# A change to a kernel

A Trainium2 kernel in raw Bass. Each change is traced through the code before it is run; then its result is given, and at the end why.

## The inputs

From the reference program:

~~~python
kernel_name = 'mk_cond_seq_d2_seqx_r4_4bc551'
~~~

The reference program's inputs, by name, type and shape:

~~~text
x: float32 [2, 1024, 288]
cond_1152: float32 [2, 288]
L0_cond_W_qkv: float32 [288, 864]
L0_cond_b_qkv: float32 [864]
L0_cond_W_proj: float32 [288, 288]
L0_cond_b_proj: float32 [288]
L0_cond_W_fc1: float32 [288, 1152]
L0_cond_b_fc1: float32 [1152]
L0_cond_W_fc2: float32 [1152, 288]
L0_cond_b_fc2: float32 [288]
L0_cond_W_ada: float32 [288, 1728]
L0_cond_b_ada: float32 [1728]
L1_cond_qkv_w: float32 [288, 864]
L1_cond_qkv_b: float32 [864]
L1_cond_proj_w: float32 [288, 288]
L1_cond_proj_b: float32 [288]
L1_cond_fc1_w: float32 [288, 1152]
L1_cond_fc1_b: float32 [1152]
L1_cond_fc2_w: float32 [1152, 288]
L1_cond_fc2_b: float32 [288]
L1_cond_ada_w: float32 [288, 1728]
L1_cond_ada_b: float32 [1728]
~~~

## The kernel

This version passes the check below. Parts that the changes do not touch are left out, as marked.

~~~python
from contextlib import ExitStack
import concourse.bass as bass
from concourse import mybir
F32 = mybir.dt.float32
F16 = mybir.dt.float16
BF16 = mybir.dt.bfloat16
ALU = mybir.AluOpType
ACT = mybir.ActivationFunctionType
AX = mybir.AxisListType
P = 128
B, L, C = 2, 1024, 288
H, D = 16, 18
FF = 4 * C
NT = B * L // P
TB = L // P
KB = 2
R = C - KB * P
EPS = 1e-6
HS, WS = 16.0, 64.0
UN = 1.0 / (HS * WS)
HG = 4
NG = B * H // HG
# ... lines 23 to 31 left out
def hidden_blocks_kernel(nc, x, cond, qkv_w, qkv_b, proj_w, proj_b, fc1_w, fc1_b, fc2_w, fc2_b,
                         ada_w, ada_b, identity, ones_rows, lo_rows, max_rows, zeros, out):
    gelus = [ACT.Gelu_apprx_tanh, ACT.Gelu]
    with ExitStack() as ctx:
# ... lines 36 to 138 left out
        w_high, w_masked = sem("w_high"), sem("w_masked")
# ... lines 140 to 154 left out
        max_mm, max_done, neg_done, split_done = (sem("max_mm"), sem("max_done"), sem("neg_done"),
                                                  sem("split_done"))
        parts_ready, max_turned, max_row = sem("parts_ready"), sem("max_turned"), sem("max_row")
        scores_ready, probs_ready, pv_done = sem("scores_ready"), sem("probs_ready"), sem("pv_done")
        o_copied, o_turned, recip_done, o_ready = (sem("o_copied"), sem("o_turned"), sem("recip_done"),
                                                   sem("o_ready"))
        proj_mm, proj_y, x_mid = sem("proj_mm"), sem("proj_y"), sem("x_mid")
        fc1_mm, g_ready, g_hi, g_split = sem("fc1_mm"), sem("g_ready"), sem("g_hi"), sem("g_split")
        fc2_mm, fc2_y, fc2_g, x_new = sem("fc2_mm"), sem("fc2_y"), sem("fc2_g"), sem("x_new")
        out_done = sem("out_done")
        N_CONST = 8
        CONSTS = 16 * 4
        FULL, MIXED = 1, 6
        def weight_jobs(l):
            jobs = []
            for w, b, dst, n, done in ((qkv_w[l], qkv_b[l], w_qkv, NW_QKV, (qkv_mm, NT * l)),
                                       (proj_w[l], proj_b[l], w_proj, C, (proj_mm, NT * l)),
                                       (fc1_w[l], fc1_b[l], w_fc1, NW_FC1, (fc1_mm, 4 * FT * l))):
                for k in range(KB):
                    jobs.append(([(slice(0, P), w[k * P:(k + 1) * P, :])], n, dst[:, k, :], dst[:, KB + k, :], done))
                src = [(slice(R * i, R * i + R), w[KB * P:C, :]) for i in range(3)]
                src += [(slice(3 * R + i, 3 * R + i + 1), b.rearrange("(a n) -> a n", a=1)) for i in range(2)]
                src += [(slice(3 * R + 2, P), zeros[0:R - 2, 0:n])]
                jobs.append((src, n, dst[:, 4, :], None, done))
            fc2_v = fc2_w[l].rearrange("(f p) n -> p f n", p=P)
            for f0, f1 in ((0, 4), (4, 8), (8, 9)):
                n = (f1 - f0) * C
                jobs.append(([(slice(0, P), fc2_v[:, f0:f1, :])], n,
                             w_fc2[:, 0, f0:f1, :].rearrange("p f n -> p (f n)"),
                             w_fc2[:, 1, f0:f1, :].rearrange("p f n -> p (f n)"), (fc2_mm, NT * l)))
            return jobs
# ... lines 186 to 198 stand in the diff
        def raw(l, i):
            if (l, i) in ACT_JOBS[1:QKV_JOBS]:
                return stacks[:].rearrange("p a m h n -> p (a m h n)").bitcast(F32)[:, NW_QKV * (i - 1):NW_QKV * i]
            return w_raw[:, 0:JOBS[l][i][1]]
        def loaded(l, i):
            if (l, i) in ACT_JOBS[0:QKV_JOBS]:
                return w_first[i], 16 * len(JOBS[l][i][0])
            jobs = (JOBS[0] + JOBS[1])[QKV_JOBS:NJ * l + i + 1]
            return w_in, 16 * sum(len(job[0]) for job in jobs)
        def scaled(l, i):
            return sum(2 + (JOBS[a][b][3] is None) for a, b in ACT_JOBS[0:ACT_JOBS.index((l, i)) + 1])
        SLOTS = 2 * KT
        FIRST_SIDE, END_SIDE, M_SLOT = 1, SLOTS - 2, SLOTS - 2
        side = []
        for j in range(HG):
            for i in range(2 * TB):
                if i in (4, 8) and j + 1 < HG:
                    side.append(("T", i // 4 - 1, j + 1))
                side.append(("S", j, i // 2, i % 2))
        cut = [len(side) * n // (END_SIDE - FIRST_SIDE) for n in range(END_SIDE - FIRST_SIDE + 1)]
        def slot_side(n):
            if n == 0:
                return [("T", 0, 0), ("T", 1, 0)], [], []
            if n == M_SLOT:
                return [], [], [("M",)]
            if n > M_SLOT:
                return [], [], []
            steps = side[cut[n - FIRST_SIDE]:cut[n - FIRST_SIDE + 1]]
            between, after = (len(steps) + 1) // 3, len(steps) // 3
            before = len(steps) - between - after
            return steps[:before], steps[before:before + between], steps[before + between:]
# ... lines 230 to 244 left out
        def attended(l, t):
            if l and (not isinstance(t, int) or t >= TB):
# ... lines 247 to 250 left out
        def _(sp):
            def load_ada(l):
                if l:
                    sp.wait_ge(part_step, 2 * PSTEPS * NG * l)
                sp.dma_start(ada_w_sb, ada_w[l].rearrange("(k p) n -> p k n", p=96)).then_inc(ada_in, 16)
                sp.dma_start(ada_b_sb, ada_b[l].rearrange("(a n) -> a n", a=1).to_broadcast([P, 6 * C])
                             ).then_inc(ada_in, 16)
            with nc.allow_non_contiguous_dma(reason="576 numbers"):
                for b in range(B):
                    sp.dma_start(cond_t[:].rearrange("p (k b) -> p k b", b=B)[:, :, b],
                                 cond[b].rearrange("(k p) -> p k", p=96)).then_inc(cond_in, 16)
            sp.dma_start(ident[:], identity).then_inc(const_in, 16)
            sp.dma_start(ones_raw[:], ones_rows).then_inc(const_in, 16)
            sp.dma_start(max_raw[:], max_rows).then_inc(const_in, 16)
            sp.dma_start(lo_row[:], lo_rows).then_inc(const_in, 16)
            load_ada(0)
            x_v = x.rearrange("b (t p) n -> p (b t) n", p=P)
            for q in range(4):
                sp.dma_start(x_sb[:, 4 * q:4 * q + 4, :], x_v[:, 4 * q:4 * q + 4, :]).then_inc(x_in, 16)
            def load_weights(l, lo, hi):
                for i in range(lo, hi):
                    if NJ * l + i >= QKV_JOBS:
                        sp.wait_ge(w_ready, NJ * l + i)
                    for rows, src in JOBS[l][i][0]:
                        dst = raw(l, i)[rows, :]
                        if len(src.shape) == 3:
                            dst = dst.rearrange("p (f n) -> p f n", n=C)
                        sp.dma_start(dst, src).then_inc(loaded(l, i)[0], 16)
            load_weights(0, 0, 1)
            sp.dma_start(fc2_bias[:], fc2_b[0].rearrange("(a n) -> a n", a=1).to_broadcast([P, C])
                         ).then_inc(fc2_bias_in, 16)
            load_weights(0, 1, NJ)
            load_ada(1)
            load_weights(1, 0, QKV_JOBS)
            load_weights(1, QKV_JOBS, QKV_JOBS + 1)
            sp.wait_ge(fc2_y, NT)
            sp.dma_start(fc2_bias[:], fc2_b[1].rearrange("(a n) -> a n", a=1).to_broadcast([P, C])
                         ).then_inc(fc2_bias_in, 16)
            load_weights(1, QKV_JOBS + 1, NJ)
            for b in range(B):
                for t in range(TB):
                    sp.wait_ge(head_o, TB * b + t + 1)
                    sp.dma_start(turned_out[b, :, t * P:(t + 1) * P, :].rearrange("h p d -> p h d"),
                                 v_sb[:, TB * b + t, :, 0:D]).then_inc(o_stored, 16)
                    if b:
                        sp.wait_ge(o_stored, 16 * (TB * b + t + 1))
                        rows = turned_out[b].rearrange("(T e) (a r) d -> e a T (r d)", e=2, r=H)
                        for e in range(2):
                            p0, n = P // 2 * e + P // H * t, P // H
                            sp.dma_start(qk_sb[p0:p0 + n, 0:TB, 0:C], rows[e, n * t:n * (t + 1)]
                                         ).then_inc(o_loaded_1, 16)
                if b == 0:
                    sp.wait_ge(o_stored, 16 * TB)
                    rows = turned_out[b].rearrange("h (a r) d -> (h a) (r d)", r=H).rearrange(
                        "(t p) (h d) -> p t h d", p=P, h=H)
                    for t in range(TB):
                        sp.dma_start(v_sb[:, t, :, 0:D], rows[:, t]).then_inc(o_loaded, 16)
            o_v = out.rearrange("b (t p) n -> p (b t) n", p=P)
            for c in range(4):
                sp.wait_ge(x_new, NT + 4 * c + 4)
                sp.dma_start(o_v[:, 4 * c:4 * c + 4, :], x_sb[:, 4 * c:4 * c + 4, :]).then_inc(out_done, 16)
            sp.wait_ge(out_done, 64)
        @block.gpsimd
        def _(pool):
            steps = [0]
            def chain(ins):
                steps[0] += 1
                ins.then_inc(w_step, 1)
# ... lines 319 to 328 stand in the diff
                        chain(nc.gpsimd.tensor_scalar(w_mask[:, 0:n], dst_hi, lo_row[:, 0:1], None, ALU.mult))
                        last = nc.gpsimd.tensor_tensor(dst_hi, w_raw[:, 0:n], w_mask[:, 0:n], ALU.subtract)
                    else:
                        last = nc.gpsimd.tensor_tensor(dst_lo, w_raw[:, 0:n], dst_hi, ALU.subtract)
                    last.then_inc(w_ready, 1)
            def finish_weights(l, i):
                _, n, dst_hi, dst_lo, _ = JOBS[l][i]
                pool.wait_ge(w_scaled, scaled(l, i))
                if dst_lo is None:
                    last = nc.gpsimd.tensor_tensor(dst_hi, raw(l, i), w_mask[:, 0:n], ALU.subtract)
                else:
                    last = nc.gpsimd.tensor_tensor(dst_lo, raw(l, i), dst_hi, ALU.subtract)
                last.then_inc(w_ready, 1)
            def head_step(s, u):
                if not isinstance(s, int) or 0 <= s - 6 < NT:
                    t = s - 6
                    pool.wait_ge(ev_mult, t + 1)
                    for i in range(2):
                        low = ev_low[:, H // 4 * C * i:H // 4 * C * (i + 1)]
                        nc.gpsimd.tensor_tensor(low, low, ev_high[i], ALU.add).then_inc(ev_paired, 1)
                t = s - 3
                if not isinstance(s, int) or 0 <= t < NT:
                    pool.wait_ge(qk_ready, NT + t + 1)
                    if not isinstance(s, int) or t > 1:
                        pool.wait_ge(qk_summed, t - 1)
                if not isinstance(s, int) or 2 <= s < NT:
                    pool.wait_ge(hi_ready[0], NT + s + 1)
                    nc.gpsimd.tensor_tensor(hs[u][:, 1, :], hn[u], hs[u][:, 0, :], ALU.subtract
                                            ).then_inc(lo_ready[0], 1)
                if not isinstance(s, int) or 0 <= t < NT:
                    multiply_slices(nc.gpsimd, t, qk_single[1 - u], D - POOLED, D, SINGLES - POOLED)
                    if not isinstance(s, int) or t > 0:
# ... lines 361 to 369 left out
            def cut_parts(src, m, order, n):
                st = stage[:, m].rearrange("p t h s -> p (t h) s")
                src4 = src.rearrange("p t (h d) -> p t h d", d=D)
# ... lines 373 to 376 left out
                first = [order.index(i) for i in (1, 2, 3)]
# ... lines 378 to 389 left out
                last = nc.gpsimd.tensor_tensor(at(first[2]), rs, at(first[1]), ALU.subtract)
                for part in range(PARTS):
# ... lines 392 to 395 left out
                    for lo, hi in pieces:
                        zeros_in = zero_col[:].unsqueeze(1).to_broadcast([P, TB * HG, hi - lo])
                        last = nc.gpsimd.tensor_tensor(at(part, lo, hi), at(f, lo, hi), zeros_in, ALU.add)
                last.then_inc(part_step, 1)
            def add_projection(l, t):
# ... lines 401 to 403 left out
                if l and isinstance(t, int) and t > 1:
# ... lines 405 to 415 left out
                    cut_parts(qk_sb[:, TB * u:TB * (u + 1), cols], m, order, 2 * n + m)
                if first_round:
                    pool.wait_ge(v_ready, NT * l + TB * (u + 1))
                else:
                    pool.wait_ge(pv_done, SLOTS * (n - 1))
                nc.gpsimd.tensor_tensor(v_group[:, u, :, :, 0:D + 1],
                                        v_sb[:, TB * u:TB * (u + 1), bass.ds(p * HG, HG), :],
                                        zero_col[:].unsqueeze(1).unsqueeze(1).to_broadcast([P, TB, HG, D + 1]),
                                        ALU.add).then_inc(vg_ready, 1)
            chain(nc.gpsimd.memset(power[:], -0.5))
            chain(nc.gpsimd.memset(zero_col[:], 0.0))
            pool.wait_ge(const_in, CONSTS)
            pool.wait_ge(stat_ready, NT)
            nc.gpsimd.tensor_tensor(rstd[:].unsqueeze(2), mean_var[:, :, 1:2],
                                    power[:].unsqueeze(1).to_broadcast([P, NT, 1]), ALU.pow).then_inc(rstd_ready, NT)
            for i in range(QKV_JOBS):
                finish_weights(0, i)
            for l in range(2):
                if l == 0:
                    for u in range(2):
                        group_parts(l, 0, u, True)
                    with pool.Fori(1, HG) as p:
                        for u in range(2):
                            group_parts(l, p, u, False)
                    split_weights(0, QKV_JOBS, FC1_JOBS)
                else:
                    for s in range(NT + LAG + 1):
                        if s == FIRST:
                            with pool.Fori(FIRST // 2, LAST // 2) as i:
                                for u in range(2):
                                    head_step(2 * i + u, u)
# ... lines 447 to 454 stand in the diff
                stats = 2 * NT * l + NT
                first = 2
                if l == 0:
                    add_projection(0, 0)
                    add_projection(0, 1)
                else:
                    first = TB - 3
                with pool.Fori(first, NT) as t:
                    add_projection(l, t)
                    invert(t - 2, stats + t - 2)
                for t in (NT - 2, NT - 1):
                    invert(t, stats + t)
                def add_mlp(t):
                    n = NT * l + t
                    pool.wait_ge(fc2_y, n + 1)
                    nc.gpsimd.tensor_tensor(y_sb[:, t % 2, :], y_sb[:, t % 2, :], ada[:, t // TB, 5, :],
                                            ALU.mult).then_inc(fc2_g, 1)
                    pool.wait_ge(fc2_g, n + 1)
                    nc.gpsimd.tensor_tensor(x_sb[:, t, :], x_sb[:, t, :], y_sb[:, t % 2, :],
                                            ALU.add).then_inc(x_new, 1)
                add_mlp(0)
                with pool.Fori(1, NT) as t:
                    add_mlp(t)
                    if l == 0:
                        invert(t - 1, stats + NT + t - 1)
                if l == 0:
                    invert(NT - 1, stats + 2 * NT - 1)
        @block.vector
        def _(dve):
            dve.wait_ge(const_in, CONSTS)
            nc.vector.tensor_copy(ident16[:], ident[:])
# ... lines 486 to 525 left out
            def scale_ada(l):
                src = ada_next if l else ada
                dve.wait_ge(ada_sum, 4 * B * (l + 1))
                nc.vector.tensor_scalar(ada[:, :, 0:4:3, :], src[:, :, 0:4:3, :], HS, None, ALU.mult)
                last = nc.vector.tensor_scalar(ada[:, :, 1:5:3, :], src[:, :, 1:5:3, :], 1.0, HS,
                                               ALU.add, ALU.mult)
                if l:
                    last = nc.vector.tensor_copy(ada[:, :, 2, :], src[:, :, 2, :])
                last.then_inc(ada_ready, 1)
# ... lines 535 to 557 left out
                nc.vector.tensor_tensor(at[:, :, :, 2], rest, at[:, :, :, 1], ALU.subtract
                                        ).then_inc(parts_ready, 1)
            def place_maxima(g, par, bk):
                dve.wait_ge(max_turned, g + 1)
                for j in range(HG):
                    nc.vector.tensor_copy(stacks[MR:MR + MROWS, par, 1, j, :],
                                          bank16(bk, BF16)[MR:MR + MROWS, :]).then_inc(max_row, 1)
            def normalise_o(g, p, u, c, bk):
                o = bank(bk).rearrange("p (k d) -> p k d", d=VW)
                dve.wait_ge(o_turned, QC * g + c + 1)
                nc.vector.reciprocal(o_recip[:, c].unsqueeze(2), o[:, :, D:D + 1]).then_inc(recip_done, 1)
                dve.wait_ge(recip_done, QC * g + c + 1)
                t0, n = TB * u + TB // QC * c, TB // QC
                nc.vector.tensor_tensor(
                    v_sb[:, t0:t0 + n, bass.ds(p * HG, HG), 0:D],
                    o[:, :, 0:D].rearrange("p (t h) d -> p t h d", h=HG),
                    o_recip[:, c].rearrange("p (t h) -> p t h", h=HG).unsqueeze(3).to_broadcast([P, n, HG, D]),
                    ALU.mult).then_inc(o_ready, 1)
            def side_slot(g, par, n, bk, done):
                for step in steps_of(n):
                    if step[0] == "T" and step[1:] in BY_DVE:
                        _, m, j = step
                        dve.wait_ge(stack_turned, NT_STEPS * g + TURNS.index((m, j)) + 1)
                        nc.vector.tensor_copy(stacks[0:SK, par, m, j, :], bank16(side_bank(bk), BF16)[0:SK, :]
                                              ).then_inc(stack_by_dve, 1)
                    elif step[0] == "S":
                        reduce_scores(g, done, side_bank(bk))
                        done += 1
                        if done == NS_STEPS:
                            split_maxima(g)
                    elif step[0] == "M":
# ... lines 589 to 605 stand in the diff
            def attention_half(l, p, u, bk, with_side, first):
# ... lines 607 to 614 stand in the diff
                    if n == O_SLOTS[1] and not first:
                        normalise_o(g - 1, p if u else p - 1, 1 - u, 1, side_bank(bk))
                        bk += 1
                    if with_side:
                        bk, done = side_slot(g + 1, 1 - u, n, bk, done)
                return bk
            def attention():
                bk, done = 0, 0
                for n in range(SLOTS):
                    bk, done = side_slot(0, 0, n, bk, done)
                bk = attention_half(0, 0, 0, bk, True, True)
                attention_half(0, 0, 1, bk, True, False)
                with dve.Fori(1, HG - 1) as p:
                    bk = attention_half(0, p, 0, 0, True, False)
                    attention_half(0, p, 1, bk, True, False)
                bk = attention_half(0, HG - 1, 0, 0, True, False)
                bk = attention_half(0, HG - 1, 1, bk, False, False)
                normalise_o(NG - 1, HG - 1, 1, 1, side_bank(bk))
            def take_projection(l, t, u, peeled):
                n = NT * l + t
                dve.wait_ge(proj_mm, n + 1)
                if not peeled:
                    dve.wait_ge(x_mid, n - 1)
                nc.vector.scalar_tensor_tensor(y_sb[:, u, :], bank(2 + u)[:, 0:C], UN, ada[:, t // TB, 2, :],
                                               ALU.mult, ALU.mult).then_inc(proj_y, 1)
            def proj_low(l, t, u):
                dve.wait_ge(hi_ready[1], NT * l + t + 1)
                nc.vector.scalar_tensor_tensor(hs[u][:, 1, :].rearrange("p (h d) -> p h d", d=D),
                                               attended(l, t), HS,
                                               hs[u][:, 0, :].rearrange("p (h d) -> p h d", d=D),
                                               ALU.mult, ALU.subtract).then_inc(lo_ready[1], 1)
            def proj_step(l, s, u):
                def inside(lag):
                    return not isinstance(s, int) or 0 <= s - lag < NT
# ... lines 649 to 656 left out
                if inside(3):
                    take_projection(l, s - 3, 1 - u, isinstance(s, int) and s - 3 < 2)
                elif inside(5):
                    nc.vector.memset(carrier[:], 0.0)
                if inside(5):
                    nc.vector.bn_aggr(mv[:, 0, :], bn[:, 0, :]).then_inc(stat_agg, 1)
                    dve.wait_ge(stat_agg, n + 1)
                    nc.vector.tensor_tensor(mean_var[:, s - 5, :], mv[:, 0, :], eps_pair[:], ALU.add
                                            ).then_inc(stat_ready, 1)
            def mlp_normalise(l, t, i):
                normalise(2, t, i % 2, NT * l + t, 2 * NT * l + NT + t, t // TB, 3)
            def mlp_chunk(l, c, last):
                for f in range(FT):
                    n = FT * (4 * l + c) + f
                    if not last and f % 2 == 0:
                        i = f // 2
                        if i:
                            low_part(2, i - 1, NT * l + 4 * (c + 1) + i - 1)
                        if i < 4:
                            mlp_normalise(l, 4 * (c + 1) + i, i)
                    dve.wait_ge(g_hi, n + 1)
                    nc.vector.scalar_tensor_tensor(gs[:, f, 1, :], g_sb[f % 2], HS, gs[:, f, 0, :],
                                                   ALU.mult, ALU.subtract).then_inc(g_split, 1)
                if last and l == 0:
                    scale_ada(1)
                    for t in range(2):
                        normalise(0, t, t, NT + t, 2 * NT + t, 0, 0)
                    for t in range(2):
                        low_part(0, t, NT + t)
                for i in range(4 + 2):
                    if i < 4:
                        n = NT * l + 4 * c + i
                        dve.wait_ge(fc2_mm, n + 1)
                        if i > 1 or l or not isinstance(c, int) or c:
# ... lines 691 to 699 stand in the diff
                        statistics(t, 2 * NT * (l + 1) + t)
            def multiply_qk(t, u):
                if not isinstance(t, int) or t:
                    dve.wait_ge(qk_paired, t)
                dve.wait_ge(qk_ready, NT + t + 1)
                multiply_slices(nc.vector, t, qk_prod, 0, 2 * PAIRS)
                if not isinstance(t, int) or t > 1:
                    dve.wait_ge(qk_summed, t - 1)
                multiply_slices(nc.vector, t, qk_single[u], 2 * PAIRS, D - POOLED).then_inc(qk_mult, 1)
            def subtract_maxima(t):
                sums = bank(6)[:, 0:H * H].rearrange("p (h k) -> p h k", h=H)
                dve.wait_ge(qk_summed, t + 1)
                nc.vector.tensor_reduce(head_max, sums, AX.X, ALU.max).then_inc(head_top, 1)
                if not isinstance(t, int) or t:
                    dve.wait_ge(head_exp, t)
                dve.wait_ge(head_top, t + 1)
                nc.vector.tensor_tensor(head_s, sums, head_max.unsqueeze(2).to_broadcast([P, H, H]),
                                        ALU.subtract).then_inc(head_sub, 1)
            def weigh_v(t, u):
                e = head_e[u].rearrange("p h k -> p k h")
                dve.wait_ge(v_ready, NT + t + 1)
                dve.wait_ge(head_exp, t + 1)
                nc.vector.tensor_reduce(head_sum[u], head_e[u], AX.X, ALU.add).then_inc(head_total, 1)
                def part(dst, k0, k1):
                    n = k1 - k0
                    return nc.vector.tensor_tensor(
                        dst.rearrange("p (k h d) -> p k h d", k=n, h=H),
                        e[:, k0:k1].unsqueeze(3).to_broadcast([P, n, H, D]),
                        v_sb[:, t, k0:k1, 0:D].unsqueeze(2).to_broadcast([P, n, H, D]), ALU.mult)
                if not isinstance(t, int) or t:
                    dve.wait_ge(ev_paired, 2 * t)
# ... lines 731 to 734 left out
                if not isinstance(t, int) or t:
# ... lines 736 to 743 left out
            def head_step(s, u):
                def inside(lag):
                    return not isinstance(s, int) or 0 <= s - lag < NT
                if inside(0) and (not isinstance(s, int) or s > 1):
# ... lines 748 to 760 left out
            dve.wait_ge(silu_ready, 1)
            spread_cond()
            dve.wait_ge(x_in, 16 * 4)
            for t in range(NT):
                nc.vector.bn_stats(bn_first[:, t, :], x_sb[:, t, :]).then_inc(stat_raw, 1)
            dve.wait_ge(stat_raw, NT)
            for t in range(NT):
                nc.vector.bn_aggr(mean_var[:, t, :], bn_first[:, t, :]).then_inc(stat_agg, 1)
            dve.wait_ge(stat_agg, NT)
            nc.vector.tensor_scalar(mean_var[:, :, 1:2], mean_var[:, :, 1:2], EPS, None, ALU.add
                                    ).then_inc(stat_ready, NT)
            add_ada_bias(0)
            scale_ada(0)
            for l in range(2):
                if l == 0:
                    for t in range(2):
                        qkv_tile(l, t, t)
                    with dve.Fori(1, TB) as i:
                        for u in range(2):
                            qkv_tile(l, 2 * i + u, u)
                    attention()
                    dve.wait_ge(part_step, 2 * PSTEPS * NG)
                    spread_cond()
                else:
                    dve.wait_ge(x_new, NT)
                    nc.vector.tensor_copy(ada[:, :, 5, :], ada_next[:, :, 5, :]).then_inc(gate_moved, 1)
                    dve.wait_ge(gate_moved, 1)
                    for s in range(FIRST):
                        head_step(s, s % 2)
                    with dve.Fori(FIRST // 2, LAST // 2) as i:
                        for u in range(2):
# ... lines 792 to 797 stand in the diff
                            proj_step(1, n, n % 2)
                    dve.wait_ge(o_loaded_1, 32 * TB)
                if l == 0:
                    for t in range(6):
                        proj_step(l, t, t % 2)
                with dve.Fori(TB // 2 if l else 3, TB - 2) as i:
                    for u in range(2):
                        proj_step(l, 2 * i + u, u)
                for t in range(NT - 4, NT + 5):
                    proj_step(l, t, t % 2)
                    i = t - (NT - 4)
                    if 1 < i < 6:
                        low_part(2, i - 2, NT * l + i - 2)
                    if i < 4:
                        mlp_normalise(l, i, i)
                dve.wait_ge(fc2_bias_in, 16 * (l + 1))
# ... lines 814 to 820 stand in the diff
        @block.scalar
        def _(act):
            act.wait_ge(cond_in, 16 * B)
# ... lines 824 to 837 stand in the diff
                    chain(nc.scalar.activation(w_mask[:, 0:n], dst_hi, ACT.Copy, scale=lo_row[:, 0:1]))
            def head_step(s, u):
                def inside(lag):
                    return not isinstance(s, int) or 0 <= s - lag < NT
                if isinstance(s, int) and s < 2:
                    if s == 0:
                        high_part(0, 0, NT, 2)
                        high_part(0, 1, NT + 1, 2)
                elif inside(0):
                    high_part(0, u, NT + s, 2)
                if inside(2):
                    take_qkv(1, s - 2, u)
                if inside(0):
                    take_hT(0, u, NT + s, hT[u])
                if inside(4):
                    t = s - 4
                    if not isinstance(s, int) or t > 1:
                        act.wait_ge(ev_mult, t - 1)
                    act.wait_ge(head_sub, t + 1)
                    nc.scalar.activation(head_e[u].rearrange("p h k -> p (h k)"),
                                         head_s.rearrange("p h k -> p (h k)"), ACT.Exp).then_inc(head_exp, 1)
            act.wait_ge(const_in, CONSTS)
            for i in range(QKV_JOBS):
                scale_weights(0, i)
            def high_part(ph, i, n, gap):
                act.wait_ge(h_ready[ph], n + 1)
                if gap:
                    act.wait_ge(turned[ph], n + 1 - gap)
                nc.scalar.activation(parts_of(ph, i)[:, 0, :], hn[i % 2], ACT.Copy).then_inc(hi_ready[ph], 1)
            def take_hT(ph, u, n, dst):
                act.wait_ge(turned[ph], n + 1)
                nc.scalar.activation(dst, bank16(u, F16)[:, 0:5 * P].rearrange("p (k n) -> p k n", k=5),
                                     ACT.Copy).then_inc(hT_ready[ph], 1)
            def take_qkv(l, t, u):
                act.wait_ge(qkv_mm, NT * l + t + 1)
                if l and isinstance(t, int) and t == 0:
# ... lines 874 to 917 left out
            def attention_half(l, p, u, bk, with_side, first):
                g, k = NG * l + 2 * p + u, 0
                for n in range(SLOTS):
                    exponents(g, n, first and n < 2, first, isinstance(g, int) and g == 1)
# ... lines 922 to 938 left out
            def proj_step(l, s, u):
                if not isinstance(s, int) or s < NT:
                    if not isinstance(s, int) or l or s > 1:
# ... lines 942 to 944 left out
                if not isinstance(s, int) or s:
                    take_hT(1, 1 - u, NT * l + s - 1, hT[1 - u])
            def mlp_chunk(l, c, last):
                t1 = 4 * (c + 1)
                for f in range(FT):
                    n = FT * (4 * l + c) + f
                    act.wait_ge(fc1_mm, n + 1)
                    if l or not isinstance(c, int) or c or f > 1:
                        act.wait_ge(g_split, n if f == 0 else n - 1)
                    nc.scalar.activation(g_sb[f % 2], bank(2 + f % 2), gelus[l], scale=UN).then_inc(g_ready, 1)
                    if f == 0 and (l or not isinstance(c, int) or c):
                        act.wait_ge(fc2_mm, NT * l + 4 * c)
                    act.wait_ge(g_ready, n + 1)
                    nc.scalar.activation(gs[:, f, 0, :], g_sb[f % 2], ACT.Copy, scale=HS).then_inc(g_hi, 1)
                    if not last and f % 2 == 1:
                        high_part(2, f // 2, NT * l + t1 + f // 2, 4)
                if not last:
                    for i in range(4):
                        take_hT(2, MLP_BANKS[i], NT * l + t1 + i, h2T[:, :, P * i:P * (i + 1)])
            for l in range(2):
                if l == 0:
                    for t in range(2):
                        qkv_tile(l, t, t, True)
                    with act.Fori(1, TB) as i:
                        for u in range(2):
                            qkv_tile(l, 2 * i + u, u, False)
                    for u in range(2):
                        take_qkv(l, NT - 2 + u, u)
                    attention()
                    act.wait_ge(o_ready, QC * NG)
                else:
                    for s in range(NT + LAG + 1):
                        if s == FIRST:
                            with act.Fori(FIRST // 2, LAST // 2) as i:
                                for u in range(2):
                                    head_step(2 * i + u, u)
# ... lines 981 to 988 stand in the diff
                            proj_step(1, n, n % 2)
                    act.wait_ge(o_loaded_1, 32 * TB)
                if l == 0:
                    for t in range(2):
                        proj_step(l, t, t)
                with act.Fori(TB // 2 if l else 1, TB - 2) as i:
                    for u in range(2):
                        proj_step(l, 2 * i + u, u)
                for i in range(6):
                    if i < 5:
                        proj_step(l, NT - 4 + i, i % 2)
                    if 0 < i < 5:
                        high_part(2, i - 1, NT * l + i - 1, 4 if l else 0)
                    if i > 1:
                        take_hT(2, FIRST_BANKS[i - 2], NT * l + i - 2, h2T[:, :, P * (i - 2):P * (i - 1)])
                mlp_chunk(l, 0, False)
                with act.Fori(1, 3) as c:
                    mlp_chunk(l, c, False)
                mlp_chunk(l, 3, True)
        @block.tensor
        def _(pe):
            def turn(ph, u, n, first, parts=None, banks=2):
                pe.wait_ge(lo_ready[ph], n + 1)
                if not first:
                    pe.wait_ge(hT_ready[ph], n + 1 - banks)
                at = bank16(u, F16)
                both = parts or hs[u]
                for s in range(2):
                    for k in range(KB):
                        blk = KB * s + k
                        nc.tensor.transpose(at[:, blk * P:(blk + 1) * P], both[:, s, k * P:(k + 1) * P], ident16[:])
# ... lines 1020 to 1035 left out
            def head_step(s, u):
                def inside(lag):
                    return not isinstance(s, int) or 0 <= s - lag < NT
                if inside(2):
                    qkv_mms(1, s - 2, u, isinstance(s, int) and s - 2 < 2)
                if inside(6):
                    t = s - 6
                    if not isinstance(s, int) or t:
# ... lines 1044 to 1050 left out
                if inside(0):
                    turn(0, u, NT + s, isinstance(s, int) and s < 2)
                if inside(3):
                    t = s - 3
                    if not isinstance(s, int) or t:
# ... lines 1056 to 1063 left out
            def stack_taken(g, m, j):
                mine = [turn for turn in TURNS if (turn in BY_DVE) == ((m, j) in BY_DVE)]
                return (stack_by_dve if (m, j) in BY_DVE else stack_by_act), len(mine) * g + mine.index((m, j)) + 1
            def side_step(g, par, step, count, bk, freed):
                sem_freed, value = freed
                pe.wait_ge(sem_freed, value)
                if step[0] == "T":
                    _, m, j = step
                    k = count["T"]
# ... lines 1073 to 1078 left out
                    count["T"] += 1
                    return stack_taken(g, m, j)
                if step[0] == "S":
                    _, j, t, half = step
                    k = count["S"]
# ... lines 1084 to 1090 left out
                    count["S"] += 1
# ... lines 1092 to 1129 left out
            def attention_half(l, p, u, bk, recent, with_side, last, first):
                g, count = NG * l + 2 * p + u, {"T": 0, "S": 0}
                def side(steps, bk):
                    for step in steps:
                        freed = side_step(g + 1, 1 - u, step, count, side_bank(bk), recent.pop(0))
# ... lines 1135 to 1137 left out
                for n in range(SLOTS):
# ... lines 1139 to 1152 left out
                    else:
                        if not last:
                            scores(g + 1, 1 - u, 0, 0, False)
                        weigh(g, u, n, first)
                        if not last:
                            scores(g + 1, 1 - u, 0, 1, False)
                return bk
            def attention():
                bk, count = 0, {"T": 0, "S": 0}
                recent = [(hT_ready[0], NT - 1), (hT_ready[0], NT), (ada_sum, 4 * B)]
                for n in range(SLOTS):
                    for step in steps_of(n):
                        recent.append(side_step(0, 0, step, count, side_bank(bk), recent.pop(0)))
# ... lines 1166 to 1191 left out
            def proj_step(l, s, u):
                if not isinstance(s, int) or s > 1:
                    proj_mms(l, s - 2, u, isinstance(s, int) and s < 4)
                turn(1, u, NT * l + s, isinstance(s, int) and s < 2)
            def mlp_chunk(l, c, last):
                pe.wait_ge(hT_ready[2], NT * l + 4 * (c + 1))
                for f in range(FT):
                    n = FT * (4 * l + c) + f
                    if l or not isinstance(c, int) or c or f > 1:
# ... lines 1201 to 1205 left out
                if not last:
# ... lines 1207 to 1209 left out
                for i in range(4):
                    n = NT * l + 4 * c + i
                    if l or not isinstance(c, int) or c or i > 1:
# ... lines 1213 to 1235 left out
            for l in range(2):
                if l:
                    pe.wait_ge(fc2_y, NT * l)
                if l == 0:
# ... lines 1240 to 1242 left out
                    pe.wait_ge(w_ready, QKV_JOBS)
# ... lines 1244 to 1254 left out
                else:
                    pe.wait_ge(w_ready, NJ + QKV_JOBS)
# ... lines 1257 to 1261 left out
                    for s in range(LAST, NT + LAG + 1):
                        head_step(s, s % 2)
                        for n in early_proj(s):
                            if n == 0:
                                pe.wait_ge(w_ready, NJ + PROJ_JOBS)
                            proj_step(1, n, n % 2)
                if l == 0:
                    pe.wait_ge(w_ready, PROJ_JOBS)
# ... lines 1270 to 1283 left out
                pe.wait_ge(w_ready, NJ * (l + 1))
# ... lines 1285 to 1325 left out
~~~

## The check

Each version is built for the chip and then run in the instruction-level simulator with its race detector on. The run must end, and the outputs must be finite and agree with the reference within bounds. A version can fail by a data race, a semaphore race, a deadlock, NaN or inf, wrong values, a read of memory that it has not written, or a refusal by the build. The simulator fills memory that was never written with NaN and refuses most reads of bytes that still belong to an earlier tile. The race detector takes semaphore waits and drains, with what follows from them, as order. Queue order serves between TensorE's matmuls and transposes, except in the row-tile case below; on another engine it does not order a compute instruction's write after an earlier compute instruction's read, whatever the distance. It also counts as data races, when nothing orders them, two engines on one PSUM bank and 32-partition quadrant, reads included; two matmuls from different row tiles of one tiling mode into one bank and quadrant; and two Pool instructions in which different Q7 cores both read or both write the same 16 partitions, the cores being counted from each operand's start partition. A wait on an engine's compute instruction covers its earlier compute instructions. Most reads of SBUF or PSUM bytes last written under another tensor's name are refused, padding included.

## Change 1, to the kernel above

~~~diff
--- before.py
+++ after.py
@@ -186,13 +186,14 @@
         JOBS = [weight_jobs(l) for l in range(2)]
         NJ = len(JOBS[0])
         QKV_JOBS, PROJ_JOBS, FC1_JOBS = 3, 6, 9
-        ACT_JOBS = [(0, i) for i in range(QKV_JOBS)] + [(1, i) for i in range(QKV_JOBS, NJ)]
+        ACT_JOBS = [(0, i) for i in range(QKV_JOBS)]
         LAST_JOB_SLOTS = (2, 6, 10)
-        NEXT_JOBS_AT = (0, 2)
+        QKV_JOBS_AT = (0, 2)
+        PROJ_JOBS_AT = (1, 2, 3)
         LAG = 6
         FIRST, LAST = 8, NT
         PEELED = [n for n in range(NT + LAG + 1) if n < FIRST or n >= LAST]
-        JOB_AT = {PEELED[i + 1]: QKV_JOBS + i for i in range(NJ - QKV_JOBS)}
+        JOB_AT = {NT + 1 + i: PROJ_JOBS + i for i in range(NJ - PROJ_JOBS)}
         def early_proj(s):
             first = NT + 2
             return (2 * (s - first), 2 * (s - first) + 1) if first <= s < first + TB // 2 else ()
@@ -319,10 +320,8 @@
                 pool.wait_ge(w_step, steps[0])
             def split_weights(l, first, end):
                 for i in range(first, end):
-                    src, n, dst_hi, dst_lo, (done, count) = JOBS[l][i]
+                    _, n, dst_hi, dst_lo, _ = JOBS[l][i]
                     pool.wait_ge(*loaded(l, i))
-                    if l:
-                        pool.wait_ge(done, count)
                     chain(nc.gpsimd.tensor_scalar(w_raw[:, 0:n], w_raw[:, 0:n], WS, None, ALU.mult))
                     chain(nc.gpsimd.tensor_copy(dst_hi, w_raw[:, 0:n]))
                     if dst_lo is None:
@@ -447,8 +446,6 @@
                         if s not in PEELED:
                             continue
                         head_step(s, s % 2)
-                        if s in JOB_AT:
-                            finish_weights(1, JOB_AT[s])
                         for n in early_proj(s - 1):
                             if n > 2:
                                 add_projection(1, n - 3)
@@ -589,17 +586,20 @@
                         place_maxima(g, par, side_bank(bk))
                     bk += 1
                 return bk, done
-            def split_weights(l, i, k):
+            jobs_done = {"high": 0, "masked": 0}
+            def split_weights(l, i):
                 src, n, dst_hi, dst_lo, (done, count) = JOBS[l][i]
                 dve.wait_ge(*loaded(l, i))
                 if l:
                     dve.wait_ge(done, count)
                 nc.vector.tensor_scalar(dst_hi, raw(l, i), WS, None, ALU.mult).then_inc(w_high, 1)
-                dve.wait_ge(w_high, k + 1)
+                jobs_done["high"] += 1
+                dve.wait_ge(w_high, jobs_done["high"])
                 if dst_lo is None:
                     nc.vector.tensor_scalar(w_mask[:, 0:n], dst_hi, lo_row[:, 0:1], None, ALU.mult
                                             ).then_inc(w_masked, 1)
-                    dve.wait_ge(w_masked, 1)
+                    jobs_done["masked"] += 1
+                    dve.wait_ge(w_masked, jobs_done["masked"])
                     dst_lo, dst_hi = dst_hi, w_mask[:, 0:n]
                 nc.vector.scalar_tensor_tensor(dst_lo, raw(l, i), WS, dst_hi, ALU.mult, ALU.subtract
                                                ).then_inc(w_ready, 1)
@@ -607,8 +607,7 @@
                 g, done = NG * l + 2 * p + u, 0
                 for n in range(SLOTS):
                     if not with_side and n in LAST_JOB_SLOTS:
-                        k = LAST_JOB_SLOTS.index(n)
-                        split_weights(0, FC1_JOBS + k, k)
+                        split_weights(0, FC1_JOBS + LAST_JOB_SLOTS.index(n))
                     if n == O_SLOTS[0]:
                         normalise_o(g, p, u, 0, side_bank(bk))
                         bk += 1
@@ -691,9 +690,10 @@
                             dve.wait_ge(x_new, n - 1)
                         nc.vector.scalar_tensor_tensor(y_sb[:, i % 2, :], bank(4 + i % 2)[:, 0:C], UN,
                                                        fc2_bias[:], ALU.mult, ALU.add).then_inc(fc2_y, 1)
-                    if l == 0 and isinstance(c, int) and c == 0 and i in NEXT_JOBS_AT:
-                        k = NEXT_JOBS_AT.index(i)
-                        split_weights(1, k, NJ - FC1_JOBS + k)
+                    if l == 0 and isinstance(c, int) and c == 0 and i in QKV_JOBS_AT:
+                        split_weights(1, QKV_JOBS_AT.index(i))
+                    if last and l == 0 and i in PROJ_JOBS_AT:
+                        split_weights(1, QKV_JOBS + PROJ_JOBS_AT.index(i))
                     if i > 1 and l == 0:
                         t = 4 * c + i - 2
                         dve.wait_ge(x_new, NT * l + t + 1)
@@ -792,6 +792,8 @@
                             head_step(2 * i + u, u)
                     for s in range(LAST, NT + LAG + 1):
                         head_step(s, s % 2)
+                        if s in JOB_AT:
+                            split_weights(1, JOB_AT[s])
                         for n in early_proj(s):
                             if n == 0:
                                 dve.wait_ge(o_loaded, 16 * TB)
@@ -814,7 +816,7 @@
                 mlp_chunk(l, 0, False)
                 if l == 0:
                     add_ada_bias(1)
-                    split_weights(1, 2, NJ - FC1_JOBS + 2)
+                    split_weights(1, len(QKV_JOBS_AT))
                 with dve.Fori(1, 3) as c:
                     mlp_chunk(l, c, False)
                 mlp_chunk(l, 3, True)
@@ -824,14 +826,12 @@
             nc.scalar.activation(silu_t[:], cond_t[:], ACT.Silu).then_inc(silu_ready, 1)
             steps = [0]
             def scale_weights(l, i):
-                src, n, dst_hi, dst_lo, (done, count) = JOBS[l][i]
+                _, n, dst_hi, dst_lo, _ = JOBS[l][i]
                 def chain(ins):
                     steps[0] += 1
                     ins.then_inc(w_scaled, 1)
                     act.wait_ge(w_scaled, steps[0])
                 act.wait_ge(*loaded(l, i))
-                if l:
-                    act.wait_ge(done, count)
                 chain(nc.scalar.activation(raw(l, i), raw(l, i), ACT.Copy, scale=WS))
                 chain(nc.scalar.activation(dst_hi, raw(l, i), ACT.Copy))
                 if dst_lo is None:
@@ -981,8 +981,6 @@
                         if s not in PEELED:
                             continue
                         head_step(s, s % 2)
-                        if s in JOB_AT:
-                            scale_weights(1, JOB_AT[s])
                         for n in early_proj(s):
                             if n == 0:
                                 act.wait_ge(o_loaded, 16 * TB)
~~~

### Trace

1. The diff in order:
 - Job tables: `ACT_JOBS` loses the layer 1 entries, `NEXT_JOBS_AT` becomes `QKV_JOBS_AT`, `PROJ_JOBS_AT = (1, 2, 3)` is new, and `JOB_AT` becomes `{NT + 1 + i: PROJ_JOBS + i}`.
 - Pool `split_weights`: the `if l` wait on `done` goes.
 - Pool head loop: `finish_weights(1, ...)` goes (reads `w_raw`, `w_mask`; waits `w_scaled`; increments `w_ready`).
 - DVE `split_weights`: the argument `k` gives way to the counters `jobs_done`, used for the waits on `w_high` and `w_masked`.
 - DVE `attention_half`: same jobs without `k`.
 - DVE `mlp_chunk`: layer 1 jobs 3, 4, 5 are split in the last chunk of layer 0 (`w_raw`, `w_proj`, `w_mask`).
 - DVE head tail: `split_weights(1, JOB_AT[s])`.
 - DVE after chunk 0: `split_weights(1, len(QKV_JOBS_AT))`.
 - ACT `scale_weights`: the `done` wait goes, and its call in the head loop goes.

2. Job numbers. Each of the qkv, proj and fc1 triples gives KB + 1 = 3 jobs, and fc2 gives 3, so NJ = 12. Layer 1 has qkv 0-2, proj 3-5, fc1 6-8, fc2 9-11. `JOB_AT` is {17:6, 18:7, 19:8, 20:9, 21:10, 22:11}. NT + LAG + 1 = 23, so the DVE loop over s from 16 to 22 visits each key once. Together with 0-2 and 3-5, all twelve jobs have a home on DVE. Coverage closes.

3. Do the removed Pool and ACT waits leave something open? Pool now calls `split_weights(0, QKV_JOBS, FC1_JOBS)` only, and `finish_weights(0, i)` only. ACT calls `scale_weights(0, i)` only. For l = 0 the `if l` branch never ran. `scaled(0, i)` sums over `ACT_JOBS[0:i+1]`, whose first three entries are unchanged. `raw` and `loaded` slice only `ACT_JOBS[1:3]` and `[0:3]`, also unchanged. These removals are inert for layer 0.

4. Do the `w_high` and `w_masked` values still agree? The final `attention_half` with `with_side` False is called once, with fc2 jobs 9, 10, 11 at slots 2, 6, 10: `w_high` 1, 2, 3, none masked. Chunk 0 of layer 0 at i = 0 and i = 2 takes layer 1 jobs 0 and 1: 4 and 5. Previously k + 1 with k = NJ - FC1_JOBS + index = 3, 4, so the same 4 and 5. After chunk 0 comes job 2: `w_high` 6, `w_masked` 1 (dst_lo is None there). Job 3 gives 7, job 4 gives 8, job 5 gives 9 with `w_masked` 2. None of these calls sits in a `Fori`: `c == 0` needs an int, and `last` is True only for c = 3. Python counting is therefore sound.

5. Layer 1 job 3 at c = 3, i = 1. Its load is issued by SP in `load_weights(1, QKV_JOBS, QKV_JOBS + 1)` after `sp.wait_ge(w_ready, NJ * l + i)` = 15. `w_ready` then stands at 12 for layer 0 plus jobs 0, 1, 2 of layer 1 = 15, so the wait is met once DVE finishes job 2. DVE waits `(proj_mm, NT)` = 16 before overwriting `w_proj`; all layer 0 projections precede the last MLP chunk. The old contents of `w_raw` were read by the instruction that increments `w_ready` to 15, or by earlier DVE ones. The load can land and job 3 completes: `w_ready` = 16.

6. Layer 1 job 4 at c = 3, i = 2. DVE runs `dve.wait_ge(*loaded(l, i))`. `loaded(1, 4)` returns `w_in` with the sum over jobs [3:17] of the concatenated list, whose last element is index 16 = layer 1 job 4. The value therefore includes the 16 from that job's own DMA. Who issues it? SP's order is:
 `load_weights(1, QKV_JOBS, QKV_JOBS + 1)`
 `sp.wait_ge(fc2_y, NT)`
 the `fc2_bias` load
 `load_weights(1, QKV_JOBS + 1, NJ)`
 So the DMA for job 4 sits behind `fc2_y` >= 16. The diff does not touch these SP lines.

7. What is `fc2_y` when DVE reaches that wait? Within `mlp_chunk` the increment comes from the DVE `scalar_tensor_tensor(... fc2_bias[:] ...).then_inc(fc2_y, 1)`, one per i < 4. Chunks 0, 1 and 2 give 4 each: 12. In chunk 3, i = 0 gives 13, i = 1 gives 14, i = 2 gives 15. The new call follows the increment in the same trip, so at i = 2 the count is 15. The sixteenth increment belongs to i = 3, later on the same DVE instruction stream.

8. Could another engine supply the sixteenth? In the printed lines Pool, PE and SP only wait on `fc2_y`; its increments follow the result of each tile on DVE. Could `w_in` reach the target otherwise? Its increments come through `loaded(l, i)[0]` in SP's `load_weights`, each job counted once, and jobs 5 and on are behind the same SP wait. Neither route frees it. The cycle is: DVE waits for `w_in` (job 4), SP waits for `fc2_y` 16, and that increment is behind DVE's wait.

9. Did the original escape this? There job 4 was handled in the head phase of layer 1, after DVE had passed all sixteen `fc2_y` increments, so the SP wait was harmless. The earlier placement of job 4 is what closes the cycle. Had it been at i = 3, the count would be 16 already.

10. Remaining places, briefly. Job 5 at i = 3 would need `w_ready` 17, after job 4, and is never reached. Jobs 6-11 at s = 17..22 wait on fc1 and fc2 done counts of layer 0 (4 * FT and NT), long met. PE's `pe.wait_ge(w_ready, NJ + PROJ_JOBS)` = 18 would match jobs 0-5. Operands are legal: DVE on SBUF tensors, already used in this form for jobs 0-2.

11. Weighing. The counters, removed waits and earlier splits hold, and no race shows before chunk 3. The wait for job 4's load at c = 3, i = 2 cannot be met on any schedule, since it depends on an increment later in DVE's own program. The forecast is a deadlock among DVE and SP, with the other engines then stalling on layer 0's last tile.

Verdict before the run: it deadlocks (chance of passing: 2 in 100).

### Result

The version deadlocked.

~~~text
DeadlockException: Deadlock detected!
simulate(): machine quiescent with 7 timeline(s) still parked — deadlock:
  Core 0: SP waits for DVE, DVE waits for SP.
  The program has branches, so an instruction said to be still to come may never run.
  Core 0: SP is stuck at I-118 (DMACopy, kernel.py:288): fc2_y (Sem188) is 15 and must be >= 16. DVE I-3055 (TensorScalarPtr, kernel.py:691) would add 1, but comes 8 instructions after I-3042, where DVE is stuck; 12 more instructions would add to it.
  Core 0: DVE is stuck at I-3042 (EventSemaphore, just before kernel.py:595): w_in (Sem121) is 448 and must be >= 464. SP I-120 (DMACopy, kernel.py:279) would add 16, but comes 1 instruction after I-118, where SP is stuck; 17 more instructions would add to it.
  Core 0: ACT is stuck at I-5368 (Activation, kernel.py:869): turned0 (Sem152) is 16 and must be >= 17. PE I-10087 (Matmult, kernel.py:1020) would add 1, but comes 8 instructions after I-10079, where PE is stuck; 9 more instructions would add to it.
  Core 0: PL is stuck at I-11672 (FusedRegOps, just before kernel.py:367): stat_ready (Sem138) is 44 and must be >= 45. DVE I-3052 (TensorTensor, kernel.py:500) would add 1, but comes 6 instructions after I-3042, where DVE is stuck; 17 more instructions would add to it.
  Core 0: PE is stuck at I-10079 (EventSemaphore, just before kernel.py:1017): fc2_y (Sem188) is 15 and must be >= 16. DVE I-3055 (TensorScalarPtr, kernel.py:691) would add 1, but comes 8 instructions after I-3042, where DVE is stuck; 12 more instructions would add to it.
~~~

## Trying a fix

Steps 6 to 8 found it: `fc2_y` 15 of 16, `w_in` 448 of 464. Jobs 4 and 5 must follow trip 3's increment. Step 10 missed a sibling: at s = 18 DVE awaits `o_loaded`, while SP's job 9 load awaits `w_ready` 21, from s = 19; place jobs 6-11 earlier.

~~~diff
--- before.py
+++ after.py
@@ -190,9 +190,9 @@
         LAST_JOB_SLOTS = (2, 6, 10)
         QKV_JOBS_AT = (0, 2)
-        PROJ_JOBS_AT = (1, 2, 3)
+        PROJ_JOBS_AT = (1, 3, 4)
         LAG = 6
         FIRST, LAST = 8, NT
         PEELED = [n for n in range(NT + LAG + 1) if n < FIRST or n >= LAST]
-        JOB_AT = {NT + 1 + i: PROJ_JOBS + i for i in range(NJ - PROJ_JOBS)}
+        JOBS_AT = {NT: range(PROJ_JOBS, FC1_JOBS), NT + 1: range(FC1_JOBS, NJ)}
         def early_proj(s):
             first = NT + 2
@@ -793,6 +793,6 @@
                     for s in range(LAST, NT + LAG + 1):
                         head_step(s, s % 2)
-                        if s in JOB_AT:
-                            split_weights(1, JOB_AT[s])
+                        for i in JOBS_AT.get(s, ()):
+                            split_weights(1, i)
                         for n in early_proj(s):
                             if n == 0:
~~~

At i = 3 `fc2_y` is already 16, so SP can load jobs 4 and 5. Jobs 6 to 11 at s = 16 and 17 release every SP load before DVE awaits `o_loaded` at s = 18. Job order, the `w_in` totals and the `w_high` counts stay consecutive. The risk is a left-out dependency in the head steps or a conflict over `w_mask`; the original kernel also used `w_raw` at s = 16 and 17, which makes that unlikely. Chance of passing: 87 in 100.

The patched version passed the check.

The run confirms that the patched lines together pass; no run was on a chip. The patch cures the cycle, keeping the splits on DVE but giving up one job per trip at s = 17 to 22. "Jobs 4 and 5 must follow trip 3's increment" holds only for SP's order as printed, under which job 5 already did; SP could instead load both before `sp.wait_ge(fc2_y, NT)`. The sibling cycle and its cure were not run alone.

## Why change 1 failed

The deciding rule comes from the code and the message: a wait cannot stand, on its own queue, ahead of the increment it depends on, even through another engine. In the passing kernel ACT and Pool took job 4 in the layer 1 head phase, so DVE never waited for that load before its own increment. A chip would hang too: the Trainium skill on debugging hangs names unsatisfiable semaphore waits as a cause.

The trace in hindsight. Steps 6 and 7 decided it: the order on SP and the count on DVE are what the message reports. The message bears step 8 out: the next increment of `fc2_y` that it names is a DVE instruction.

Step 11 is false in "the other engines then stalling on layer 0's last tile": of the engines outside the cycle, only PE waits for that tile's `fc2_y` itself. ACT waits for `turned0` 17, layer 1's first tile, which stands behind PE's wait and so depends on that tile only through PE. Pool waits for `stat_ready` 45, likely tile 12's statistics.

Step 10 checked only the done counts for jobs 6 to 11, not what SP still had to do after their loads. It so missed the cycle over `o_loaded` that the code shows at s = 18, which no run reached. The patched version does not have it.

To carry over. When a job that waits for a load moves to another engine or to another place on its engine, find where the load stands on the issuing queue, and check that no wait ahead of it needs an increment that the moved job now precedes. Check also what stands behind the load on that queue, and do this for every job in the sequence, not only the first that fails.
